# A change to a kernel

A Trainium2 kernel in raw Bass. Each change is traced through the code before it is run; then its result is given, and at the end why.

## The kernel

This version passes the check below. Parts that the changes do not touch are left out, as marked.

~~~python
from contextlib import ExitStack
import concourse.bass as bass
from concourse import mybir
from concourse.alu_op_type import AluOpType as ALU
ACT = mybir.ActivationFunctionType
AX = mybir.AxisListType
F32 = mybir.dt.float32
BF16 = mybir.dt.bfloat16
I32 = mybir.dt.int32
U16 = mybir.dt.uint16
P = 128
U = 16
BIG = float(1 << 20)
EPS = 1e-5
class Phase(ExitStack):
# ... lines 16 to 23 left out
    def sem(self, name):
        self.sems.append(self.nc.alloc_semaphore(f"{name}_{self.number}"))
        return self.sems[-1]
# ... lines 27 to 32 left out
def loop(eng, turns, body):
    body(0, True)
    with eng.Fori(1, turns) as i:
        body(i, False)
def pairs(eng, n, body):
    with eng.Fori(0, n // 2) as i:
# ... lines 39 to 44 left out
class Shapes:
    def __init__(s, n, d, edges, experts, hid0, gin_hid, hid1):
        s.N, s.D, s.E, s.X = n, d, edges, experts
        s.H0, s.HG, s.H1 = hid0, gin_hid, hid1
        s.NB = -(-n // P)
        s.LAST = n - (s.NB - 1) * P
        s.PP = max(p for p in range(1, P + 1) if edges % p == 0)
        s.EP = edges // s.PP
        bound = (edges + s.NB * (P - 1)) // P
        s.NT = -(-bound // U) * U
        s.R = 9
        s.NW = -(-((edges + s.NB * (2 * P - 1)) // (2 * P)) // s.R) * s.R
        s.MT = -(-((2 * n + experts * (P - 1)) // P) // 4) * 4
        s.ROW = d + 1
def constants(nc, sh, c, ctx):
    sb = lambda n, s, t: ctx.enter_context(nc.sbuf_tensor(n, s, t))
# ... lines 61 to 70 left out
    with Phase(nc) as x:
        rowi = x.enter_context(nc.sbuf_tensor("rowi", [P, P], I32))
        parti = x.enter_context(nc.sbuf_tensor("parti", [P, 1], I32))
# ... lines 74 to 77 left out
        def _(g):
            g.iota(rowi[:, :], [[1, P]], base=0, channel_multiplier=0).then_inc(iota_done, 1)
            g.iota(parti[:, :], [[1, 1]], base=0, channel_multiplier=1).then_inc(iota_done, 1)
# ... lines 81 to 94 left out
def edges(nc, sh, c, dram, src, dst, weight, x):
    NB, EP, PP, NT, D = sh.NB, sh.EP, sh.PP, sh.NT, sh.D
    FAR = float(1 << 18)
    tiles, size = (NT, sh.NW), (P, 2 * P)
    with Phase(nc) as cx:
        sb = lambda n, s, t: cx.enter_context(nc.sbuf_tensor(f"e_{n}", s, t))
        ps = lambda n, s: cx.enter_context(nc.psum_tensor(f"e_{n}", s, F32))
        sem = lambda n: cx.sem(f"e_{n}")
        rec = c.edge_rec
# ... lines 104 to 110 stand in the diff
        one, junk = sb("one", [P, EP], BF16), sb("junk", [P, 2, EP], BF16)
        pick = sb("pick", [P, 2 * NB - 1], BF16)
        rank = sb("rank", [P, P], BF16)
        sel = sb("sel", [NB, 2, NB, P], BF16)
        seen, offs = sb("seen", [NB, EP], F32), sb("offs", [NB, EP], F32)
        highi, split = sb("highi", [NB, EP], I32), sb("split", [NB, 2, EP], BF16)
        number, diag = sb("number", [NB, 2], F32), sb("diag", [NB, 2, NB], F32)
        cnt = sb("cnt", [P, NB], F32)
        tot, cum = sb("tot", [P, 2, NB], F32), sb("cum", [P, 2, NB], F32)
        nti = sb("nti", [P, 2, NB], I32)
        meta = sb("meta", [P, 2, 4, NB], F32)
        first = sb("first", [P, NB], F32)
        near = sb("near", [P, 2, EP], F32)
# ... lines 124 to 126 left out
        ti, tf = sb("ti", [P, NT], I32), sb("tf", [P, NT], F32)
        past = sb("past", [NB, 2, NT + NB], F32)
        startf, lenf = sb("startf", [P, 2, NT], F32), sb("lenf", [P, NT], F32)
# ... lines 130 to 135 left out
        names = ("filled", "d_in", "s_in", "w_in", "x_in", "iota_done", "marked", "counted", "made", "split_done", "numbered",
                 "totals", "meta_done", "cols", "past_done", "spread", "ranked", "nearer", "tallied", "begun", "capped", "fell", "befores",
                 "step", "recs", "copied", "stored", "st_done", "mv_done", "sd_done", "shifted", "norm_done", "hi_done",
                 "rest_done", "mid_done", "low_done", "scanned")
        (filled, d_in, s_in, w_in, x_in, iota_done, marked, counted, made, split_done, numbered, totals, meta_done, cols,
         past_done, spread, ranked, nearer, tallied, begun, capped, fell, befores, step, recs, copied, stored, st_done, mv_done, sd_done,
# ... lines 142 to 144 left out
        def _(s):
            s.dma_start(dk[0:PP, 0:EP], dst.rearrange("(p t) -> p t", t=EP)).then_inc(d_in, 16)
            s.dma_start(c.x[:, 0:NB - 1, :], x[0:(NB - 1) * P, :].rearrange("(b p) d -> p b d", p=P)).then_inc(x_in, 16)
            s.wait_ge(capped, 1)
            with nc.allow_non_contiguous_dma(reason="one key of each partition"):
                s.dma_start(dk[0:PP - 1, EP:EP + 1],
                            dst[EP:PP * EP].rearrange("(p t) -> p t", t=EP)[:, 0:1]).then_inc(d_in, 16)
            s.wait_ge(filled, 2)
            s.dma_start(c.x[0:sh.LAST, NB - 1, :], x[(NB - 1) * P:sh.N, :]).then_inc(x_in, 16)
            for z in range(2):
                s.dma_start(dram.spread[sh.E + z * P:sh.E + (z + 1) * P, :], padrow[:, :]).then_inc(stored, 16)
            s.dma_start(dram.rec[sh.E:sh.E + P, :], padrec[:, :]).then_inc(stored, 16)
            s.wait_ge(recs, 1)
            s.wait_ge(copied, 3)
            s.dma_start(dram.rec[0:sh.E, :].rearrange("(p t) f -> p (t f)", t=EP),
                        rec[0:PP, :, :].rearrange("p t f -> p (t f)")).then_inc(stored, 16)
            s.wait_ge(stored, 64)
        @block.gpsimd
        def _(g):
# ... lines 164 to 167 left out
            g.iota(ti[:, :], [[1, NT]], base=0, channel_multiplier=0).then_inc(iota_done, 1)
            def low(b):
                g.wait_ge(mid_done, b + 1)
                g.tensor_tensor(c.xs[:, b, 2, :], rest[:, b % 2, :], c.xs[:, b, 1, :], ALU.subtract).then_inc(low_done, 1)
            for b in range(NB):
# ... lines 173 to 175 left out
                g.tensor_tensor(rest[:, b % 2, :], c.xn[:, b, :], c.xs[:, b, 0, :], ALU.subtract).then_inc(rest_done, 1)
# ... lines 177 to 180 left out
        def _(v):
# ... lines 182 to 185 left out
            v.memset(dk[:, EP:EP + 1], 1 << 20).then_inc(capped, 1)
            v.memset(pick[:, :], 0.0)
            v.memset(c.start[1][:, :], 0)
            v.memset(c.blkno[1][:, :], 0)
# ... lines 190 to 192 left out
            for k in range(2):
                if k == 0:
                    v.wait_ge(d_in, 32)
                    after(v.tensor_scalar(blk[0:PP, 0, :], dk[0:PP, 0:EP], 7, None, ALU.logical_shift_right))
# ... lines 197 to 199 left out
                for b in range(NB):
                    v.tensor_scalar(hot(k, b), blk[0:PP, k, :], float(b), None, ALU.is_equal).then_inc(marked, 1)
            v.wait_ge(counted, 2)
            v.tensor_tensor_scan(seen[:, :], one[0:NB, :], psR[0:NB, 1, 0:EP], 0.0, ALU.mult, ALU.add).then_inc(scanned, 1)
            v.tensor_reduce(number[:, 0:1], psR[0:NB, 0, 0:EP], AX.X, ALU.add).then_inc(scanned, 1)
            v.wait_ge(scanned, 2)
            after(v.tensor_tensor(offs[:, :], seen[:, :], psR[0:NB, 1, 0:EP], ALU.subtract))
# ... lines 207 to 210 left out
            v.tensor_scalar(diag[:, 1, :], c.ident[0:NB, 0:NB], seen[:, EP - 1:EP], None, ALU.mult).then_inc(numbered, 1)
# ... lines 212 to 232 left out
            def nearest(b):
                v.wait_ge(ranked, b + 1)
                a, w = near[0:PP, b % 2, :], psR[0:PP, b % 2, 0:EP]
# ... lines 236 to 285 left out
            def table(k):
# ... lines 287 to 290 left out
                v.tensor_scalar(c.base[k][:, :], psB[:, k, 0:m], 128.0, None, ALU.mult)
                v.tensor_copy(c.order[k][:, 2:], psB[:, k, m:m + NB])
                if k == 0:
                    blkno, start = c.blkno[0][:, :], c.start[0][:, :]
                else:
                    rows = lambda tab: tab.rearrange("p (t u) -> p t u", u=U)
                    blkno, start = (rows(tab[1][:, :])[:, :, 0:sh.R] for tab in (c.blkno, c.start))
                    v.tensor_copy(rows(c.blkno[1][:, :])[:, 1:NB, sh.R], psB[:, 1, m:m + NB - 1])
                turns = lambda tab: tab if k == 0 else tab.rearrange("p (t r) -> p t r", r=sh.R)
                v.tensor_copy(blkno, turns(psB[:, k, 0:m]))
                v.wait_ge(begun, k + 1)
                v.tensor_scalar(start, turns(startf[:, k, 0:m]), float(sh.E), None, ALU.min)
            table(0)
            after(v.tensor_tensor(lenf[:, :], psL[:, 0:NT], startf[:, 0, :], ALU.subtract))
            v.tensor_scalar(c.skip[:, :], lenf[:, :], c.part[:, 0:1], BIG, ALU.is_le, ALU.mult)
            nearest(18)
            nearest(19)
            table(1)
# ... lines 309 to 311 left out
            v.scalar_tensor_tensor(rec[0:PP, :, 3], near[0:PP, 0, :], 0.0, near[0:PP, 1, :], ALU.add, ALU.min).then_inc(recs, 1)
            after(v.tensor_tensor(falls[0:PP, :], dk[0:PP, 0:EP], dk[0:PP, 1:EP + 1], ALU.is_gt))
            v.tensor_reduce(fallsum[0:PP, :], falls[0:PP, :], AX.X, ALU.add).then_inc(fell, 1)
            v.wait_ge(befores, 1)
            v.tensor_copy(c.fall_count[:, :], psT[:, NB:NB + 1])
            v.scalar_tensor_tensor(c.before_dst[:, :], psT[:, 0:NB], -1.0, meta[:, 0, 1, :], ALU.add, ALU.add)
# ... lines 318 to 361 left out
        def _(a):
            a.dma_start(sk[0:PP, :], src.rearrange("(p t) -> p t", t=EP)).then_inc(s_in, 16)
            a.dma_start(wt[0:PP, :], weight.rearrange("(p t) -> p t", t=EP)).then_inc(w_in, 16)
# ... lines 365 to 368 left out
            a.copy(rec[0:PP, :, 0], sk[0:PP, :]).then_inc(copied, 1)
            a.wait_ge(d_in, 32)
            a.copy(rec[0:PP, :, 1], dk[0:PP, 0:EP]).then_inc(copied, 1)
            a.wait_ge(w_in, 16)
            a.copy(rec[0:PP, :, 2], wt[0:PP, :]).then_inc(copied, 1)
            def count(b):
# ... lines 375 to 377 left out
                a.activation(junk[0:PP, b % 2, :], hot(0, b), ACT.Copy, accum_out=cnt[0:PP, b:b + 1]).then_inc(tallied, 1)
# ... lines 379 to 385 left out
            for b in range(NB + 2):
# ... lines 387 to 389 left out
                if 1 <= b <= NB:
                    a.wait_ge(norm_done, b)
                    a.copy(c.xs[:, b - 1, 0, :], c.xn[:, b - 1, :]).then_inc(hi_done, 1)
                if b >= 2:
                    a.wait_ge(rest_done, b - 1)
                    a.copy(c.xs[:, b - 2, 1, :], rest[:, b % 2, :]).then_inc(mid_done, 1)
def order_records(nc, sh, c, dram):
    NB, EP, PP = sh.NB, sh.EP, sh.PP
    with Phase(nc) as cx:
        sb = lambda n, s, t: cx.enter_context(nc.sbuf_tensor(f"or_{n}", s, t))
        block_of = sb("block", [PP, EP], I32)
        hot = sb("hot", [PP, EP], U16)
# ... lines 402 to 428 left out
        def _(g):
            falls = g.alloc_register("po_falls")
            g.load([falls], c.fall_count[0:1, 0:1])
            with g.If_ne(falls, 0):
                g.wait_ge(placed, 1)
                def column(t, first):
# ... lines 435 to 438 left out
                    g.tensor_copy(row[:, :], flat(c.edge_rec[0:PP, w, :])).then_inc(taken, 1)
# ... lines 440 to 444 left out
                g.wait_ge(sent, 16 * EP)
# ... lines 446 to 448 left out
def spread_rows(nc, sh, c, dram, w0, b0):
    D, NB, NT, ROW = sh.D, sh.NB, sh.NT, sh.ROW
    KC, turns = D // P, NT // U
    assert turns == NB + 1
    with Phase(nc) as cx:
        sb = lambda n, s, t: cx.enter_context(nc.sbuf_tensor(n, s, t))
        ps = lambda n, s, t: cx.enter_context(nc.psum_tensor(n, s, t))
        sem = lambda n: cx.sem(n)
# ... lines 457 to 460 left out
        hot = sb("hot1", [P, U, P], BF16)
# ... lines 462 to 477 left out
        def _(s):
# ... lines 479 to 481 left out
            def turn(i, first):
                at = windows_of(nc, s, regs, c.start[0], i, sh.E)
                for j in range(U):
                    if not first:
                        s.wait_ge(key_done, U * i + j - U + 1)
                    s.dma_start(c.rec[:, bass.ds(U * i + j, 1), :],
                                dram.rec[bass.ds(at[j], P), :].rearrange("(p o) f -> p o f", o=1)).then_inc(rec_in[j], 16)
            loop(s, turns, turn)
        @block.vector
        def _(v):
            def turn(i, first):
                for j in range(U):
# ... lines 494 to 501 left out
                    v.tensor_tensor(place[:, j:j + 1], c.rec[:, w, 3], c.skip[:, w], ALU.add).then_inc(key_done, 1)
# ... lines 503 to 519 left out
        def _(t):
            regs = [t.alloc_register(f"pe_b{j}") for j in range(U)]
            def turn_pair(i, first, h):
                for j in (h, h + 1):
# ... lines 524 to 526 left out
                    t.transpose(psH[:, j % 2, 0:P], hot[:, j, :], c.identb[:, :]).then_inc(turned, 1)
# ... lines 528 to 564 left out
        def _(a):
# ... lines 566 to 571 left out
            def scale_pair(i, h):
                for j in (h, h + 1):
                    a.wait_ge(rows_done, U * i + j + 1)
                    a.wait_ge(key_done, U * i + j + 1)
                    a.activation(pay[:, j, 0:D], psG[:, j % 2, 0:D], ACT.Copy,
                                 scale=c.rec[:, bass.ds(U * i + j, 1), 2]).then_inc(pay_done, 1)
# ... lines 578 to 602 left out
def reduce_net(nc, sh, c, dram, w0):
    D, NB, ROW, R = sh.D, sh.NB, sh.ROW, sh.R
    KC, B, T = D // P, 5, 3
    turns = sh.NW // R
    with Phase(nc) as cx:
        sb = lambda n, s, t: cx.enter_context(nc.sbuf_tensor(f"r_{n}", s, t))
        ps = lambda n, s: cx.enter_context(nc.psum_tensor(f"r_{n}", s, F32))
        sem = lambda n: cx.sem(f"r_{n}")
        rows = sb("rows", [P, R, 2, ROW], F32)
        krel, hot = sb("krel", [P, R, 2], F32), sb("hot", [P, R, 2, P], F32)
# ... lines 613 to 619 left out
        (cleared, w_in, counted, keyed, ready, summed, added, picked, turned, nT_done, down, new, st_done, mv_done, sd_done,
         rs_done, normed, total) = (sem(n) for n in names)
# ... lines 622 to 635 left out
        def _(s):
            regs = [s.alloc_register(f"sp_r{j}") for j in range(U)]
            def turn(i):
                s.load(regs, c.start[1][0:1, bass.ds(i * U, U)])
                at = [s.snap(r, min_val=0, max_val=sh.E) for r in regs[0:R]]
                for j in range(R):
                    if not (isinstance(i, int) and i == 0):
                        s.wait_ge(summed, R * i + j - R + 1)
                    s.dma_start(rows[:, j, :, :].rearrange("p o f -> p (o f)"),
                                dram.spread[bass.ds(at[j], 2 * P), :].rearrange("(p o) f -> p (o f)", o=2)).then_inc(row_in[j], 16)
# ... lines 646 to 649 left out
        def _(g):
            reg, ahead = g.alloc_register("po_r"), g.alloc_register("po_r2")
            g.memset(c.agg[:, 10:20, 0:2 * D], 0.0).then_inc(cleared, 1)
            g.memset(c.colsum[:, :], 0.0).then_inc(total, 1)
            def keys(i, z):
# ... lines 655 to 659 left out
                base = c.base[1][:, bass.ds(R * i + z, T)].rearrange("p (t o) -> p t o", o=1).to_broadcast([P, T, 2])
                g.tensor_tensor(krel[:, z:z + T, :], rows[:, z:z + T, :, D], base, ALU.subtract).then_inc(keyed, 1)
            def pick(i):
# ... lines 663 to 666 left out
                g.tensor_tensor(nin[:, :], flat(c.agg[:, b, 0:D]), flat(c.agg[:, b, D:2 * D]), ALU.add).then_inc(picked, 1)
# ... lines 668 to 673 left out
            def collect(i):
                b = block_of(g, reg, i)
                g.wait_ge(normed, i)
# ... lines 677 to 728 left out
        def _(a):
            ahead = a.alloc_register("ac_r2")
            nil = c.zero[:, 0:D].rearrange("p (o q) -> p o q", o=1).to_broadcast([P, 2 * (NB - 20), D])
            a.copy(c.agg[:, 20:NB, 0:2 * D].rearrange("p b (h q) -> p (b h) q", q=D), nil).then_inc(cleared, 1)
# ... lines 733 to 735 left out
            def norm(i):
# ... lines 737 to 740 left out
                a.activation(flat(c.xn[:, b, :]), flat(c.x[:, b, :]), ACT.Identity, bias=shift[:, 0:1],
                             scale=rs[:, 0:1]).then_inc(normed, 1)
# ... lines 743 to 748 left out
        def _(v):
            regs = [v.alloc_register(f"ve_r{j}") for j in range(U)]
            reg = v.alloc_register("ve_rb")
            v.memset(c.agg[:, 0:10, 0:2 * D], 0.0).then_inc(cleared, 1)
# ... lines 753 to 755 left out
            def mark(i, z):
# ... lines 757 to 761 left out
                v.tensor_tensor(hot[:, z:z + T, :, :].rearrange("p t o k -> p (t o) k"), row, key, ALU.is_equal).then_inc(ready, 1)
# ... lines 763 to 826 left out
        r.c, r.sh = c, sh
# ... lines 828 to 842 left out
    X = val.shape[-1]
# ... lines 844 to 853 left out
def route0(nc, sh, c, wr, br):
    D, X = sh.D, sh.X
    KC = D // P
    cap = float(-(-sh.N * 5 // (4 * X)))
    with Phase(nc) as cx:
        sb = lambda n, s, t: cx.enter_context(nc.sbuf_tensor(n, s, t))
        ps = lambda n, s, t: cx.enter_context(nc.psum_tensor(n, s, t))
        sem = lambda n: cx.sem(n)
        wrt = sb("wr", [P, KC, X], F32)
        brt = sb("br", [P, X], F32)
# ... lines 864 to 868 left out
        hot = [sb(f"r_hot{q}", [P, 1, X], F32) for q in range(2)]
# ... lines 870 to 881 left out
        def _(s):
            s.dma_start(wrt[:, :, :], wr.rearrange("(k p) n -> p k n", p=P)).then_inc(w_in, 16)
            s.dma_start(brt[:, :], br.partition_broadcast(P)).then_inc(w_in, 16)
# ... lines 885 to 939 left out
def ffn0(nc, sh, c, table, w1, b1, w2, b2, gamma, beta, eps1):
    D, NB, X, H = sh.D, sh.NB, sh.X, sh.H0
    KC, HC = D // P, H // P
    F, W = 2 * HC, 2 * P
# ... lines 944 to 946 left out
    with Phase(nc) as cx:
        sb = lambda n, s, t: cx.enter_context(nc.sbuf_tensor(f"f_{n}", s, t))
        ps = lambda n, s: cx.enter_context(nc.psum_tensor(f"f_{n}", s, F32))
        sem = lambda n: cx.sem(f"f_{n}")
        w1t, b1t = sb("w1", [P, KC, 2 * H], F32), sb("b1", [P, F], F32)
        w2t, b2t = sb("w2", [P, F, D], F32), sb("b2", [P, 2, D], F32)
        g_t, be_t = sb("gamma", [P, D], F32), sb("beta", [P, 1, D], F32)
        scale = sb("scale", [P, 2], F32)
        xT, hT = sb("xT", [P, 2, KC, W], F32), sb("hT", [P, 2, F, W], F32)
# ... lines 956 to 969 left out
        def _(sp):
# ... lines 971 to 983 left out
            sp.dma_start(g_t[:, :], gamma.partition_broadcast(P)).then_inc(g_in, 16)
            sp.dma_start(be_t[:, 0, :], beta.partition_broadcast(P)).then_inc(g_in, 16)
            sp.dma_start(scale[:, 0:1], eps1.partition_broadcast(P)).then_inc(eps_in, 16)
            for lo, hi in groups:
                sp.wait_ge(normed, 2 * hi)
                sp.dma_start(table[lo * P:hi * P, :].rearrange("(b p) d -> p b d", p=P), c.agg[:, lo:hi, 0:D]).then_inc(stored, 16)
            sp.wait_ge(stored, 16 * G)
# ... lines 991 to 1045 left out
        def _(a):
# ... lines 1047 to 1066 left out
            def norms(z):
                lo, hi = groups[z]
                a.wait_ge(ready, z + 1)
                for b in range(lo, hi):
                    a.activation(c.agg[:, b, 0:D], c.x[:, b, :], ACT.Identity, bias=shift[:, b:b + 1],
                                 scale=c.rs[:, b:b + 1]).then_inc(normed, 1)
                    a.activation(c.xn[:, b, :], c.x[:, b, :], ACT.Identity, bias=shift1[:, b:b + 1],
                                 scale=rs1[:, b:b + 1]).then_inc(normed, 1)
# ... lines 1075 to 1157 left out
class Gather:
    def __init__(m, nc, cx, c, sh, name, table, F, sums):
        sb = lambda n, s, t: cx.enter_context(nc.sbuf_tensor(f"{name}_{n}", s, t))
        sem = lambda n: cx.sem(f"{name}_{n}")
        m.c, m.sh, m.table, m.F, m.sums = c, sh, table, F, sums
        m.H, m.B = U // 2, 4
        m.turns = sh.NT // U
        m.rows = sb("grows", [P, U, F], F32)
        m.hot = sb("hot", [P, U, P], F32)
        m.idx = sb("idx", [P, U], I32)
# ... lines 1168 to 1177 left out
    def issue(m, g):
        def turn(i, first):
            for j in range(U):
                if not first:
                    g.wait_ge(m.summed, U * i + j - U + 1)
                if j % m.H == 0:
                    g.wait_ge(m.ready, 2 * i + j // m.H + 1)
                tick(g, m.ticks)
                g.indirect_dma_start(m.rows[:, j, :], None, m.table,
                                     bass.IndirectOffsetOnAxis(ap=m.idx[:, j:j + 1], axis=0)).then_inc(m.row_in[j], 16)
        loop(g, m.turns, turn)
    def window(m, t, i, j):
        if j % m.H == 0:
            t.wait_ge(m.ready, 2 * i + j // m.H + 1)
# ... lines 1192 to 1194 left out
        t.matmul(m.psA[:, j % m.B, 0:m.F], m.hot[:, j, :], m.rows[:, j, :], start=True, stop=True).then_inc(m.summed, 1)
    def prepare(m, v, i, h):
        H, c = m.H, m.c
        w = bass.ds(U * i + H * h, H)
        if not (isinstance(i, int) and i == 0):
            v.wait_ge(m.summed, U * i - U + H * h + H)
        v.tensor_copy(m.idx[:, H * h:H * h + H], c.idx[:, w])
        key = c.krel[:, w].rearrange("p (h o) -> p h o", o=1).to_broadcast([P, H, P])
        row = m.psK[:, 0:P].rearrange("p (o k) -> p o k", o=1).to_broadcast([P, H, P])
        v.tensor_tensor(m.hot[:, H * h:H * h + H, :], row, key, ALU.is_equal).then_inc(m.ready, 1)
# ... lines 1205 to 1211 left out
    def turns_of(m, eng, turn):
# ... lines 1213 to 1215 left out
        with eng.Fori(3, m.turns) as i:
            turn(i)
def gather_gin1(nc, sh, c, table, table2, w1a, b1a, w1b, b1b, w2a, eps2):
    D, NB, H = sh.D, sh.NB, sh.HG
    KC, HC = D // P, H // P
    with Phase(nc) as cx:
        sb = lambda n, s, t: cx.enter_context(nc.sbuf_tensor(f"g1_{n}", s, t))
        ps = lambda n, s: cx.enter_context(nc.psum_tensor(f"g1_{n}", s, F32))
        sem = lambda n: cx.sem(f"g1_{n}")
        m = Gather(nc, cx, c, sh, "g1", table, D, c.xn)
        wa, wb, wc = sb("wa", [P, KC, H], F32), sb("wb", [P, HC, H], F32), sb("wc", [P, HC, H], F32)
        ba, bb = sb("ba", [P, HC], F32), sb("bb", [P, HC], F32)
        scale = sb("scale", [P, 2], F32)
        xin = sb("xin", [P, D], F32)
        xT, h1T, h2T = sb("xT", [P, D], F32), sb("h1T", [P, H], F32), sb("h2T", [P, H], F32)
        out = sb("out", [P, H], F32)
# ... lines 1232 to 1235 left out
        down, out_done, kept, stored = (sem(n) for n in ("down", "out_done", "kept", "stored"))
        block = cx.enter_context(nc.Block())
        @block.sync
        def _(s):
            reg = s.alloc_register("sp_g1")
            with nc.allow_non_contiguous_dma(reason="a few hundred biases"):
                s.dma_start(wa[:, :, :], w1a.rearrange("(k p) n -> p k n", p=P)).then_inc(w_in, 16)
                s.dma_start(ba[:, :], b1a.rearrange("(h p) -> p h", p=P)).then_inc(w_in, 16)
                s.dma_start(wb[:, :, :], w1b.rearrange("(k p) n -> p k n", p=P)).then_inc(w_in, 16)
                s.dma_start(bb[:, :], b1b.rearrange("(h p) -> p h", p=P)).then_inc(w_in, 16)
                s.dma_start(wc[:, :, :], w2a.rearrange("(k p) n -> p k n", p=P)).then_inc(w_in, 16)
                s.dma_start(scale[:, 0:1], eps2.partition_broadcast(P)).then_inc(eps_in, 16)
            def store(i):
                s.load([reg], c.order[0][0:1, bass.ds(i, 1)])
                blk = s.snap(reg, min_val=0, max_val=NB - 1)
                s.wait_ge(out_done, i - 1)
                s.dma_start(table2[bass.ds(blk * P, P), :], out[:, :]).then_inc(stored, 16)
            with s.Fori(2, NB + 2) as i:
                store(i)
            s.wait_ge(stored, 16 * NB)
# ... lines 1256 to 1259 left out
        def _(t):
# ... lines 1261 to 1277 left out
            def second(i, h):
                if h == 0:
                    t.wait_ge(act1, i - 1)
                for k in range(HC):
                    ins = t.matmul(ps2[:, h * P:(h + 1) * P], wb[:, k, h * P:(h + 1) * P], h1T[:, k * P:(k + 1) * P],
                                   start=(k == 0), stop=(k == HC - 1))
                if h == HC - 1:
                    ins.then_inc(up2, 1)
            def third(i, z):
# ... lines 1287 to 1289 left out
                for k in (2 * z, 2 * z + 1):
                    ins = t.matmul(psO[:, :], h2T[:, k * P:(k + 1) * P], wc[:, k, :], start=(k == 0), stop=(k == HC - 1))
# ... lines 1292 to 1313 left out
        def _(a):
# ... lines 1315 to 1317 left out
            def network(i):
                a.load([reg], c.order[0][0:1, bass.ds(i, 1)])
# ... lines 1320 to 1325 left out
                for h in range(HC):
# ... lines 1327 to 1329 left out
                for h in range(HC):
# ... lines 1331 to 1333 left out
                if not (isinstance(i, int) and i == 2):
                    a.wait_ge(stored, 16 * i - 32)
                a.copy(out[:, :], psO[:, :]).then_inc(out_done, 1)
                a.activation(flat(c.agg[:, bass.ds(blk, 1), :]), psO[:, :], ACT.Copy, scale=scale[:, 1:2]).then_inc(kept, 1)
            network(2)
            with a.Fori(3, NB + 2) as i:
# ... lines 1340 to 1347 left out
def gather_sums(v, m, regs, after=None, late=None, finish=None):
    def turn(i):
        m.prepare(v, i, 0)
        if not (isinstance(i, int) and i == 0):
            for j in range(m.H, U):
                m.add(v, regs, i - 1, j)
        v.load(regs, m.c.blkno[0][0:1, bass.ds(i * U, U)])
# ... lines 1355 to 1359 left out
        for j in range(m.H):
# ... lines 1361 to 1366 left out
        late()
    turn(2)
    turn(3)
    with v.Fori(4, m.turns) as i:
        turn(i)
    for j in range(m.H, U):
        m.add(v, regs, m.turns - 1, j)
    if after:
# ... lines 1375 to 1381 stand in the diff
        sb = lambda n, s, t: cx.enter_context(nc.sbuf_tensor(f"g2_{n}", s, t))
# ... lines 1383 to 1398 stand in the diff
            with nc.allow_non_contiguous_dma(reason="a few hundred biases"):
                s.dma_start(w[:, :, :], w2b.rearrange("(k p) n -> p k n", p=P)).then_inc(w_in, 16)
                s.dma_start(bh[:, :], b2a.rearrange("(h p) -> p h", p=P)).then_inc(w_in, 16)
                s.dma_start(bo[:, :], b2b.rearrange("(o n) -> o n", o=1)).then_inc(w_in, 16)
                s.dma_start(wgt[:, :, :], wg.rearrange("(k p) n -> p k n", p=P)).then_inc(w_in, 16)
                s.dma_start(bgt[:, :], bg.rearrange("(o n) -> o n", o=1)).then_inc(w_in, 16)
            reg = s.alloc_register("sp_g2")
            def store(i):
                s.load([reg], c.order[0][0:1, bass.ds(i, 1)])
# ... lines 1408 to 1416 stand in the diff
        @block.tensor
        def _(t):
            reg = t.alloc_register("pe_g2")
            t.sem_inc(act, 1)
            t.sem_inc(normed, 1)
            t.sem_inc(noted, 1)
            def rows_in(i):
                if isinstance(i, int) and i == 2:
# ... lines 1425 to 1427 left out
                for k in range(HC):
                    ins = t.transpose(psT[:, k * P:(k + 1) * P], hin[:, k * P:(k + 1) * P], c.ident[:, :])
                ins.then_inc(turned, 1)
            def last(i, z):
                if z == 0:
                    t.wait_ge(act, i)
                    t.wait_ge(normed, i - 1)
                else:
                    t.load([reg], c.order[0][0:1, bass.ds(i, 1)])
                    blk = t.snap(reg, min_val=0, max_val=NB - 1)
                for k in (2 * z, 2 * z + 1):
                    t.matmul(psO[:, 0:D], hT[:, k * P:(k + 1) * P], w[:, k, :], start=(k == 0), stop=False)
                if z:
                    t.matmul(psO[:, 0:D], c.ones[0:1, :], bo[:, :], start=False, stop=False)
                    t.matmul(psO[:, 0:D], c.ident[:, :], flat(c.x[:, bass.ds(blk, 1), :]), start=False,
                             stop=True).then_inc(down, 1)
            def turn_pay(i):
                t.wait_ge(normed, i)
                t.wait_ge(noted, i - 1)
                for k in range(KC):
                    ins = t.transpose(psX[:, k * P:(k + 1) * P], pay[:, k * P:(k + 1) * P], c.ident[:, :])
                ins.then_inc(payed, 1)
            def score(i):
                t.wait_ge(payT_done, i - 1)
                for k in range(KC):
                    t.matmul(psX[:, D:D + X], payT[:, k * P:(k + 1) * P], wgt[:, k, :], start=(k == 0), stop=False)
                t.matmul(psX[:, D:D + X], c.ones[0:1, :], bgt[:, :], start=False, stop=True).then_inc(scored, 1)
# ... lines 1455 to 1476 left out
        def _(a):
# ... lines 1478 to 1480 left out
            def keep(i):
                a.load([ahead], c.order[0][0:1, bass.ds(i, 1)])
# ... lines 1483 to 1488 left out
            def norm(i):
                a.wait_ge(shifted, i - 1)
                if not (isinstance(i, int) and i == 2):
                    a.wait_ge(payed, i - 2)
                    a.wait_ge(stored, 16 * i - 32)
                a.activation(pay[:, :], psO[:, 0:D], ACT.Identity, bias=shift[:, 0:1], scale=rs[:, 0:1]).then_inc(normed, 1)
            def lift(i):
                a.wait_ge(payed, i - 1)
                a.copy(payT[:, :], psX[:, 0:D]).then_inc(payT_done, 1)
            def note(i):
                a.load([own], c.order[0][0:1, bass.ds(i, 1)])
                blk = a.snap(own, min_val=0, max_val=NB - 1)
                a.wait_ge(scored, i - 1)
                a.copy(flat(c.lg[:, bass.ds(blk, 1), :]), psX[:, D:D + X]).then_inc(noted, 1)
            def network(i):
                a.load([reg], c.order[0][0:1, bass.ds(i, 1)])
                blk = a.snap(reg, min_val=0, max_val=NB - 1)
                a.wait_ge(m.added, U * i)
                a.copy(hin[:, :], flat(c.agg[:, bass.ds(blk, 1), :])).then_inc(picked, 1)
# ... lines 1508 to 1516 left out
                for h in range(HC):
                    ins = a.activation(hT[:, h * P:(h + 1) * P], psT[:, h * P:(h + 1) * P], ACT.Relu, bias=bh[:, h:h + 1])
# ... lines 1519 to 1523 left out
            with a.Fori(4, NB + 2) as i:
# ... lines 1525 to 1532 left out
        def _(v):
            regs = [v.alloc_register(f"ve_g2_{j}") for j in range(U)]
            def after(i):
                v.wait_ge(down, i - 1)
                v.bn_stats(st[:, :], psO[:, 0:D]).then_inc(st_done, 1)
                v.wait_ge(st_done, i - 1)
                tick(v, m.ticks)
                v.bn_aggr(mv[:, :], st[:, :]).then_inc(mv_done, 1)
            def finish(i):
                v.wait_ge(sd_done, i - 1)
                v.reciprocal(rs[:, :], sd[:, :]).then_inc(rs_done, 1)
# ... lines 1544 to 1550 stand in the diff
        ps = lambda n, s, t: cx.enter_context(nc.psum_tensor(n, s, t))
        sem = lambda n: cx.sem(n)
        S = [P, NB, X]
        cop, key = sb("x_cop", S, F32), sb("x_key", S, F32)
        hot = [sb(f"x_hot{q}", S, F32) for q in range(2)]
        down = sb("x_down", S, F32)
        best = sb("x_best", [P, NB, 2], F32)
        tmp = sb("x_tmp", [P, NB, 1], F32)
        wts = sb("x_wts", [P, NB, 2], F32)
# ... lines 1560 to 1562 left out
        nti = sb("x_nti", [P, X], I32)
        place = sb("x_place", [P, 2, NB, 1], F32)
        placei = sb("x_placei", [P, 2, NB], I32)
# ... lines 1566 to 1575 left out
        numi = sb("x_numi", [P, NB], I32)
        tno, tni = sb("x_tno", [P, MT], F32), sb("x_tni", [P, MT], I32)
# ... lines 1578 to 1581 left out
        names = ("x_b_in", "x_step", "x_marked", "x_ranked", "x_to_exp", "x_exp", "x_iota")
        stored = sem("x_stored")
        b_in, step, marked, ranked, to_exp, exp_done, iota_done = (sem(n) for n in names)
        e_in = sem("x_e_in")
        laned, owned, tiled, numbered = sem("x_laned"), sem("x_owned"), sem("x_tiled"), sem("x_numbered")
        half = (0, NB // 2 + 1, NB)
        block = cx.enter_context(nc.Block())
        @block.sync
        def _(s):
# ... lines 1591 to 1605 stand in the diff
            g.iota(numi[:, :], [[P, NB]], base=1, channel_multiplier=1).then_inc(iota_done, 1)
            g.iota(tni[:, :], [[1, MT]], base=0, channel_multiplier=0).then_inc(iota_done, 1)
            for z in range(4):
                q, lo, hi = z // 2, half[z % 2], half[z % 2 + 1]
                g.wait_ge(tiled, z + 1)
                nb = num[:, lo:hi].rearrange("p (b o) -> p b o", o=1).to_broadcast([P, hi - lo, MT])
                g.tensor_tensor(slots[:, q, lo:hi, 0, :], tiles[:, lo:hi, :], nb, ALU.mult).then_inc(numbered, 1)
        @block.tensor
# ... lines 1614 to 1631 left out
        def _(v):
# ... lines 1633 to 1644 left out
            top_two(v, after, c.lg[:, :, :], [h[:, :, :] for h in hot], key[:, :, :], tmp[:, :, :], best[:, :, :],
# ... lines 1646 to 1649 left out
            after(v.tensor_tensor(key[:, :, :], hot[0][:, :, :], hot[1][:, :, :], ALU.add))
# ... lines 1651 to 1671 left out
            for q in range(2):
                after(v.tensor_tensor(cop[:, :, :], hot[q][:, :, :], first[:, :, :], ALU.mult))
# ... lines 1674 to 1679 left out
                if q == 0:
                    v.wait_ge(stored, 32)
# ... lines 1682 to 1706 left out
def experts1(nc, sh, c, dram, out):
    D, X, H, MT = sh.D, sh.X, sh.H1, sh.MT
    KC, HC = D // P, H // P
    R = 4
    with Phase(nc) as cx:
        sb = lambda n, s, t: cx.enter_context(nc.sbuf_tensor(n, s, t))
        ps = lambda n, s, t: cx.enter_context(nc.psum_tensor(n, s, t))
        sem = lambda n: cx.sem(n)
        rows = sb("e_rows", [P, R, D], F32)
        xT = sb("e_xT", [P, 2, D], F32)
        w1 = sb("e_w1", [P, 2, KC, H], F32)
        hT = sb("e_hT", [P, 2, H], F32)
# ... lines 1719 to 1728 left out
        def tiles(eng, body):
            for j in range(R):
                body(j, j, j == 0)
            with eng.Fori(1, MT // R - 1) as i:
# ... lines 1733 to 1739 left out
        def _(t):
# ... lines 1741 to 1761 left out
            def second_product(n, j, e):
                if not (isinstance(n, int) and n < 2):
                    t.wait_ge(biased, n - 1)
                for q in range(2):
                    t.wait_ge(act, 2 * n + q + 1)
                    for k in range(4):
                        f = 4 * q + k
                        ins = t.matmul(psY[:, j % 2, 0:D], hT[:, j % 2, f * P:(f + 1) * P], c.e2[:, bass.ds(e, 1), f, :],
                                   start=(f == 0), stop=(f == HC - 1))
# ... lines 1771 to 1784 left out
        def _(a):
# ... lines 1786 to 1791 left out
            def tile(n, j, first):
# ... lines 1793 to 1798 left out
                for q in range(2):
                    a.wait_ge(up, 2 * n + q + 1)
                    for f in range(4 * q, 4 * q + 4):
                        ins = a.activation(hT[:, j % 2, f * P:(f + 1) * P], psH[:, q, (f % 4) * P:(f % 4 + 1) * P],
                                           ACT.Gelu, bias=c.eb1[:, bass.ds(e, 1), f])
# ... lines 1804 to 1808 left out
        def _(v):
            ahead, own = v.alloc_register("ve_ahead"), v.alloc_register("ve_own")
            def stage(n, j):
# ... lines 1812 to 1816 left out
                v.tensor_copy(w1[:, j % 2, :, :].rearrange("p k h -> p (k h)"),
                              c.e1[:, bass.ds(e, 1), :, :].rearrange("p o k h -> p (o k h)")).then_inc(w1_done, 1)
# ... lines 1819 to 1838 left out
        def _(g):
            def fetch(n):
                if n >= R:
                    g.wait_ge(xturn, n - R + 1)
                g.indirect_dma_start(rows[:, n % R, :], None, dram.tok,
# ... lines 1844 to 1858 left out
def program(nc, x, src, dst, weight, gw, gb, wr, br, f1, fb1, f2, fb2, gamma, beta, w1a, b1a, w1b, b1b, w2a, b2a,
            w2b, b2b, eps1, eps2, wg, bg, ew1, eb1, ew2, eb2, out):
    sh = Shapes(x.shape[0], x.shape[1], src.shape[0], wr.shape[1], f1.shape[2], w1a.shape[1], ew1.shape[2])
    c, dram = Names(), Names()
    def scratch(name, shape, dt):
        return nc.dram_tensor(name, shape, dt, kind="Internal").ap()
    dram.rec = scratch("records", [sh.E + P, 4], F32)
    dram.spread = scratch("spread_rows", [sh.E + 2 * P, sh.ROW], F32)
    dram.tok = scratch("tokens", [sh.NB * P, sh.D], F32)
    dram.t1 = scratch("table1", [sh.NB * P, sh.D], F32)
    dram.t2 = scratch("table2", [sh.NB * P, sh.HG], F32)
    with ExitStack() as ctx:
        sb = lambda n, s, t: ctx.enter_context(nc.sbuf_tensor(n, s, t))
        constants(nc, sh, c, ctx)
        c.x = sb("x", [P, sh.NB, sh.D], F32)
        c.mv = sb("mv_x", [P, sh.NB, 2], F32)
        c.st = sb("st_x", [P, sh.NB, 6], F32)
        c.rs = sb("rs_x", [P, sh.NB], F32)
        c.gate = sb("gate0", [P, 2], F32)
        c.expert = sb("expert0", [P, 2], I32)
        c.colsum = sb("colsum", [P, sh.D], F32)
        c.lg = sb("logits", [P, sh.NB, sh.X], F32)
        c.tile_expert = sb("tile_expert", [P, 1 + sh.MT], I32)
# ... lines 1882 to 1921 stand in the diff
        'L1_gnn_W1b', 'L1_gnn_b1b', 'L1_gnn_W2a', 'L1_gnn_b2a', 'L1_gnn_W2b', 'L1_gnn_b2b', 'L1_gnn_eps1',
        'L1_gnn_eps2', 'L1_ffn_Wg', 'L1_ffn_bg', 'L1_ffn_W1', 'L1_ffn_b1', 'L1_ffn_W2', 'L1_ffn_b2']
def kernel(**inputs):
    import numpy as np
    import concourse.bacc as bacc
    from concourse.bass_utils import run_bass_kernel_spmd
    nc = bacc.Bacc("TRN2", target_bir_lowering=False, num_devices=1)
    arrays, args = {}, []
# ... lines 1930 to 1938 left out
~~~

## The check

Each version is built for the chip and then run in the instruction-level simulator with its race detector on. The run must end, and the outputs must be finite and agree with the reference within bounds. A version can fail by a data race, a semaphore race, a deadlock, NaN or inf, wrong values, a read of memory that it has not written, or a refusal by the build. The simulator fills memory that was never written with NaN and refuses most reads of bytes that still belong to an earlier tile.

## Change 1, to the kernel above

~~~diff
--- before.py
+++ after.py
@@ -104,7 +104,8 @@
         dk, sk = sb("dk", [P, EP + 1], I32), sb("sk", [P, EP], I32)
         blk = sb("blk", [P, 2, EP], I32)
         wt = sb("wt", [P, EP], F32)
-        hot1 = sb("hot", [P, NB, EP], BF16)
+        over = NB * 3 * D // 2
+        hot1 = c.room[:, over:over + NB * EP // 2].bitcast(BF16).rearrange("p (b t) -> p b t", b=NB)
         early = c.xs[:, :, :, :].rearrange("p b q d -> p (b q d)")
         hot = lambda k, b: hot1[0:PP, b, :] if k else early[0:PP, b * EP:(b + 1) * EP]
         falls, fallsum = sb("falls", [P, EP], F32), sb("fallsum", [P, 1], F32)
@@ -1375,7 +1376,7 @@
         for i in (m.turns - 1, m.turns):
             after(i)
             finish(i)
-def gather_gin2(nc, sh, c, dram, table, b2a, w2b, b2b, wg, bg):
+def gather_gin2(nc, sh, c, dram, table, b2a, w2b, b2b, wg, bg, ew1):
     D, NB, H, X = sh.D, sh.NB, sh.HG, sh.X
     HC, KC = H // P, D // P
     with Phase(nc) as cx:
@@ -1383,16 +1384,18 @@
         ps = lambda n, s: cx.enter_context(nc.psum_tensor(f"g2_{n}", s, F32))
         sem = lambda n: cx.sem(f"g2_{n}")
         m = Gather(nc, cx, c, sh, "g2", table, H, c.agg)
-        w, bh, bo = sb("w", [P, HC, D], F32), sb("bh", [P, HC], F32), sb("bo", [1, D], F32)
+        free = c.room[:, NB * H:NB * H + HC * D + 2 * H]
+        w = free[:, 0:HC * D].rearrange("p (k d) -> p k d", k=HC)
+        hin, hT = free[:, HC * D:HC * D + H], free[:, HC * D + H:HC * D + 2 * H]
+        bh, bo = sb("bh", [P, HC], F32), sb("bo", [1, D], F32)
         wgt, bgt = sb("wg", [P, KC, X], F32), sb("bg", [1, X], F32)
         st, mv, sd, rs, shift = (sb(n, [P, f], F32) for n, f in (("st", 6), ("mv", 2), ("sd", 1), ("rs", 1), ("shift", 1)))
         pay, payT = sb("pay", [P, D], F32), sb("payT", [P, D], F32)
-        hin, hT = sb("hin", [P, H], F32), sb("hT", [P, H], F32)
         psT, psO, psX = ps("psT", [P, 512]), ps("psO", [P, 512]), ps("psX", [P, 512])
         names = ("w_in", "picked", "turned", "act", "down", "kept", "st_done", "mv_done", "sd_done", "rs_done", "shifted",
-                 "normed", "payed", "payT_done", "scored", "noted", "stored")
+                 "normed", "payed", "payT_done", "scored", "noted", "stored", "e_in")
         (w_in, picked, turned, act, down, kept, st_done, mv_done, sd_done, rs_done, shifted, normed, payed, payT_done,
-         scored, noted, stored) = (sem(n) for n in names)
+         scored, noted, stored, e_in) = (sem(n) for n in names)
         block = cx.enter_context(nc.Block())
         @block.sync
         def _(s):
@@ -1408,9 +1411,13 @@
                 blk = s.snap(reg, min_val=0, max_val=NB - 1)
                 s.wait_ge(normed, i)
                 s.dma_start(dram.tok[bass.ds(blk * P, P), :], pay[:, :]).then_inc(stored, 16)
-            with s.Fori(2, NB + 2) as i:
+            for e in range(X):
+                store(e + 2)
+                s.dma_start(c.e1[:, e, :, :], ew1[e, :, :].rearrange("(k p) n -> p k n", p=P)).then_inc(e_in, 16)
+            with s.Fori(X + 2, NB + 2) as i:
                 store(i)
             s.wait_ge(stored, 16 * NB)
+            s.wait_ge(e_in, 16 * X)
         @block.gpsimd
         def _(g):
             m.issue(g)
@@ -1544,7 +1551,7 @@
                 v.wait_ge(rs_done, i - 1)
                 v.scalar_tensor_tensor(shift[:, :], mv[:, 0:1], -1.0, rs[:, :], ALU.mult, ALU.mult).then_inc(shifted, 1)
             gather_sums(v, m, regs, after, lambda: v.wait_ge(w_in, 80), finish)
-def gate1(nc, sh, c, dram, eb1, eb2, ew1, ew2, out):
+def gate1(nc, sh, c, dram, eb1, eb2, ew2, out):
     D, NB, X, MT = sh.D, sh.NB, sh.X, sh.MT
     with Phase(nc) as cx:
         sb = lambda n, s, t: cx.enter_context(nc.sbuf_tensor(n, s, t))
@@ -1591,15 +1598,13 @@
             s.dma_start(out[0:(NB - 1) * P, :].rearrange("(b p) d -> p b d", p=P), c.x[:, 0:NB - 1, :]).then_inc(stored, 16)
             s.dma_start(out[(NB - 1) * P:sh.N, :], c.x[0:sh.LAST, NB - 1, :]).then_inc(stored, 16)
             for e in range(X):
-                s.dma_start(c.e1[:, e, :, :], ew1[e, :, :].rearrange("(k p) n -> p k n", p=P)).then_inc(e_in, 16)
-            for e in range(X):
                 s.dma_start(c.e2[:, e, :, :], ew2[e, :, :].rearrange("(h p) n -> p h n", p=P)).then_inc(e_in, 16)
             s.dma_start(c.eb[:, :], eb2.rearrange("e n -> (e n)").partition_broadcast(P)).then_inc(b_in, 16)
             s.wait_ge(b_in, 16)
             with nc.allow_non_contiguous_dma(reason="the biases as columns"):
                 for e in range(X):
                     s.dma_start(c.eb1[:, e, :], eb1[e, :].rearrange("(f p) -> p f", p=P)).then_inc(e_in, 16)
-            s.wait_ge(e_in, 48 * X)
+            s.wait_ge(e_in, 32 * X)
             s.wait_ge(stored, 32)
         @block.gpsimd
         def _(g):
@@ -1882,40 +1887,41 @@
         c.tok_at = sb("token_from", [P, sh.MT], I32)
         c.tok_to = sb("token_to", [P, sh.MT], I32)
         c.tok_w = sb("token_weight", [P, sh.MT], F32)
+        c.e2 = sb("e2", [P, sh.X, sh.H1 // P, sh.D], F32)
+        room = c.e2[:, :, :, :].rearrange("p x h d -> p (x h d)")
+        ROOM = sh.X * sh.H1 // P * sh.D
+        c.room = room
+        c.agg = room[:, 0:sh.NB * sh.HG].rearrange("p (b f) -> p b f", b=sh.NB)
+        c.xs = room[:, 0:sh.NB * 3 * sh.D // 2].bitcast(BF16).rearrange("p (b q d) -> p b q d", b=sh.NB, q=3)
+        tables = room[:, ROOM - 3 * sh.NT:ROOM].rearrange("p (q t) -> p q t", q=3)
+        c.krel, c.idx, blkno0 = tables[:, 0, :], tables[:, 1, :].bitcast(I32), tables[:, 2, :].bitcast(I32)
+        order0 = sb("order0", [P, sh.NB + 2], I32)
         with ExitStack() as low:
             sl = lambda n, s, t: low.enter_context(nc.sbuf_tensor(n, s, t))
             c.xn = sl("xn", [P, sh.NB, sh.D], F32)
-            with ExitStack() as windows:
-                sw = lambda n, s, t: windows.enter_context(nc.sbuf_tensor(n, s, t))
-                c.start = [sw(f"start{k}", [P, n], I32) for k, n in enumerate((sh.NT, sh.NB * U))]
-                c.base = [sw(f"base{k}", [P, n], F32) for k, n in enumerate((sh.NT, sh.NW))]
-                c.blkno = [sw(f"blkno{k}", [P, n], I32) for k, n in enumerate((sh.NT, sh.NB * U))]
-                c.order = [sw(f"order{k}", [P, sh.NB + 2], I32) for k in range(2)]
-                c.skip = sw("skip", [P, sh.NT], F32)
-                c.idx = sw("idx_w", [P, sh.NT], I32)
-                c.krel = sw("krel", [P, sh.NT], F32)
-                c.rec = sw("rec_w", [P, sh.NT, 4], F32)
-                with nc.sbuf_tensor("xs", [P, sh.NB, 3, sh.D], BF16) as xs:
-                    c.xs = xs
-                    with ExitStack() as early:
-                        se = lambda n, s, t: early.enter_context(nc.sbuf_tensor(n, s, t))
-                        c.edge_rec = se("edge_rec", [P, sh.EP, 4], F32)
-                        c.fall_count = se("fall_count", [P, 1], I32)
-                        c.before_dst = se("before_dst", [P, sh.NB], F32)
-                        edges(nc, sh, c, dram, src, dst, weight, x)
-                        order_records(nc, sh, c, dram)
-                    spread_rows(nc, sh, c, dram, gw, gb)
-                c.agg = sw("agg", [P, sh.NB, sh.HG], F32)
-                reduce_net(nc, sh, c, dram, gw)
-                route0(nc, sh, c, wr, br)
-                ffn0(nc, sh, c, dram.t1, f1, fb1, f2, fb2, gamma, beta, eps1)
-                gather_gin1(nc, sh, c, dram.t1, dram.t2, w1a, b1a, w1b, b1b, w2a, eps2)
-                gather_gin2(nc, sh, c, dram, dram.t2, b2a, w2b, b2b, wg, bg)
+            c.start = [sl(f"start{k}", [P, n], I32) for k, n in enumerate((sh.NT, sh.NB * U))]
+            c.base = [sl(f"base{k}", [P, n], F32) for k, n in enumerate((sh.NT, sh.NW))]
+            c.blkno = [blkno0, sl("blkno1", [P, sh.NB * U], I32)]
+            c.order = [order0, sl("order1", [P, sh.NB + 2], I32)]
+            c.skip = sl("skip", [P, sh.NT], F32)
+            c.rec = sl("rec_w", [P, sh.NT, 4], F32)
+            with ExitStack() as early:
+                se = lambda n, s, t: early.enter_context(nc.sbuf_tensor(n, s, t))
+                c.edge_rec = se("edge_rec", [P, sh.EP, 4], F32)
+                c.fall_count = se("fall_count", [P, 1], I32)
+                c.before_dst = se("before_dst", [P, sh.NB], F32)
+                edges(nc, sh, c, dram, src, dst, weight, x)
+                order_records(nc, sh, c, dram)
+            spread_rows(nc, sh, c, dram, gw, gb)
+            reduce_net(nc, sh, c, dram, gw)
+            route0(nc, sh, c, wr, br)
+            ffn0(nc, sh, c, dram.t1, f1, fb1, f2, fb2, gamma, beta, eps1)
+            gather_gin1(nc, sh, c, dram.t1, dram.t2, w1a, b1a, w1b, b1b, w2a, eps2)
+        c.e1 = sb("e1", [P, sh.X, sh.D // P, sh.H1], F32)
+        gather_gin2(nc, sh, c, dram, dram.t2, b2a, w2b, b2b, wg, bg, ew1)
         c.eb = sb("eb", [P, sh.X * sh.D], F32)
         c.eb1 = sb("eb1", [P, sh.X, sh.H1 // P], F32)
-        c.e1 = sb("e1", [P, sh.X, sh.D // P, sh.H1], F32)
-        c.e2 = sb("e2", [P, sh.X, sh.H1 // P, sh.D], F32)
-        gate1(nc, sh, c, dram, eb1, eb2, ew1, ew2, out)
+        gate1(nc, sh, c, dram, eb1, eb2, ew2, out)
         experts1(nc, sh, c, dram, out)
 _INS = ['x', 'src', 'dst', 'edge_weight', 'L0_gnn_weight', 'L0_gnn_bias', 'L0_ffn_Wr', 'L0_ffn_br', 'L0_ffn_W1',
         'L0_ffn_b1', 'L0_ffn_W2', 'L0_ffn_b2', 'L0_ffn_gamma', 'L0_ffn_beta', 'L1_gnn_W1a', 'L1_gnn_b1a',
~~~

### Trace

1. Hunks in order.
 - `edges`: `hot1` leaves its own tile for `c.room[:, over:over + NB * EP // 2]`, viewed as BF16.
 - `gather_gin2`: `w`, `hin`, `hT` become slices of `c.room` from column `NB * H`. A semaphore `e_in` is added. SP loads `c.e1` between eight unrolled stores.
 - `gate1`: the `ew1` loads go, and its wait falls from `48 * X` to `32 * X`.
 - `program`: `c.e2` is allocated first. `c.agg`, `c.xs`, `krel`, `idx`, `blkno[0]` become views of it, and `order0` gets its own tile. `c.e1` is allocated after `low` closes and before `gather_gin2`.

2. Sizes. The input shapes are not printed, so they are inferred. `for k in (2 * z, 2 * z + 1)` and `psT [P, 512]` give HG = 512. `f = 4 * q + k` gives H1/P = 8. `c.agg[:, 10:20, 0:2 * D]` and the merge `p b (h q) -> p (b h) q` fit D = 256. `assert turns == NB + 1` fixes NT = 16(NB+1). A consistent set is N = 3000, E = 48000, X = 8: NB = 24, PP = 128, EP = 375, bound = (48000+3048)//128 = 398, NT = 400 = 16·25. These are used below as likely values.

3. Layout of `room` in fp32 columns. ROOM = 8·8·256 = 16384. `xs` is 0..24·3·256/2 = 9216. `agg` is 0..12288. `hot1` is 9216..9216+4500 = 13716, and 4500 words give 9000 BF16 = 24·375, so the rearrange divides exactly. `free` is 12288..12288+1024+1024 = 14336. `tables` start at 16384−1200 = 15184. No view meets `tables`, and `free` begins exactly where `agg` ends.

4. Does `hot1` meet another user in `edges`? `hot(0, b)` lives in `early`, which is `xs`: the last piece ends at 24·375 = 9000 BF16, inside its 18432. `hot(1, b)` begins past `xs`. The splits `c.xs[:, b, 0..2, :]` overwrite only `early`, an overlap that exists in the old version under the same `hot` lambda. `table(0)` writes `blkno` at 15984..16384. No new pair of accesses appears in this phase.

5. Does `agg` overlay live `xs` data? `reduce_net` clears `c.agg` with `g.memset(c.agg[:, 10:20, ...])`, `a.copy(c.agg[:, 20:NB, ...])` and `v.memset(c.agg[:, 0:10, ...])`. The printed readers of `xs` are in `edges` and, presumably, `spread_rows`, each in its own `Phase` with its own `Block`. In the old code `xs` was released by its `with` before `agg` was allocated, so ordering was already needed across that phase end. The end of `Phase` is left out, so its exact barrier is not visible; the code reuses tiles across phases everywhere. All three clears together cover blocks 0..23 and 512 columns, so no stale BF16 bits of `xs` or `hot1` are seen as sums.

6. Do `krel`, `idx`, `blkno[0]`, `order[0]` survive to `gather_gin2`, whose allocation now comes after `low` is closed? `prepare` reads `c.idx[:, w]` and `c.krel[:, w]`; `gather_sums` loads `m.c.blkno[0]`; the stores load `c.order[0]`. The first three sit in `room`, at 15184 and up, and `order0` is taken with `sb` from the outer context. `c.x`, `c.lg`, `c.agg` are outer too. What died is `xn`, `start`, `base`, `blkno1`, `order1`, `skip` and `rec`. In the printed lines of `gather_gin2` none of these is named; its gather is built with `c.agg` as sums where `gather_gin1` used `c.xn`. Lines 1483 to 1488 are left out.

7. Does `e1` land on bytes still in use? It takes the space of `xn` and the window tables and, being larger than these, also space above them that `gather_gin1`'s own tiles had. `gather_gin1` ends with SP's `s.wait_ge(stored, 16 * NB)` and its block; the `xn` sums are consumed by its network before those stores. The first `e1` DMA is issued only after `store(2)`, itself behind `s.wait_ge(normed, 2)`. That needs gather and network work of the new phase, so the load starts well inside it.

8. The SP loop by hand. `t.sem_inc(normed, 1)` makes the base 1. e = 0: `store(2)` waits normed ≥ 2, met by `norm(2)`; the DMA adds 16 to `stored`; then `e1[:, 0]` adds to `e_in`. e = 7: `store(9)`. Then `Fori(10, 26)` runs 10..25. The stores number 8 + 16 = 24 = NB, so `s.wait_ge(stored, 384)` is met exactly.

9. Can the `e1` traffic deadlock `norm`? `norm(i)` waits `stored` ≥ 16i−32; for i = 3 that is 16, the first store. SP does not wait on `e_in` before the end, so it cannot hold a store back other than by bandwidth. Only one store is in flight: `store(i+1)` needs `norm(i+1)`, which needs `store(i)` landed. The Trainium skill's DMA page warns that a shared semaphore with two DMAs in flight can pass early; `stored` stays single-flight, and `e_in` is waited only at its total of 128, which only all eight loads can reach. No semaphore race follows.

10. `hin`, `hT` and `w` as views. `a.copy(hin[:, :], ...)`, `t.transpose(..., hin[:, k * P:...])`, `hT[:, k * P:...]` and `w[:, k, :]` keep shapes [P,512], [P,512] and [P,4,256]. Producers are unchanged: the DMA with `w_in`, ScalarE with `picked` and `act`. The five `w_in` DMAs still total 80, as `late` waits. The `w` load starts at once and writes 12288..13312, last used by `hot1` in `edges`, phases earlier.

11. `gate1`. e2 gives 8·16 and eb1 8·16, 256 = 32·8, so the wait agrees with its increments. The e2 load overwrites all of `room`, including `agg` and `tables`; no printed line of `gate1` or `experts1` reads them, and `gather_gin2` is closed before. `experts1` reads `c.e1`, complete after `s.wait_ge(e_in, 16 * X)`.

12. Space in `gather_gin2`: x 24576, room 65536, e1 65536, `grows` 32768, `hot` 8192, `pay` and `payT` 2048, `bo` 1024, about 500 of small tiles: 200180 bytes. Persistent small tiles (colsum 1024, lg 768, st 576, mv 192, token and expert tables about 900, order0 104, constants of a few KiB) bring it to about 207000 against the SBUF page's approximate 208 KiB = 212992. It fits with a small margin, which explains moving `w`, `hin`, `hT`.

13. Space in `ffn0` grows by 65536 − 49152 − 4800, about 11.6 KB. With x, room, xn at 114688, the `low` tables near 15240 and persistents near 7000, about 137000 is held. H0 is not printed: at H0 = 512 the printed tiles of the phase need about 40 KB. At 1024 the printed tiles need `w1` 16384, `w2` 16384, `xT` 4096, `hT` 32768 and about 4200 more, 73.8 KB, giving near 211 KB with them alone. That is the tightest place. The total cannot be formed, so it stays a risk and not a finding.

14. Legality of views. The views keep dim 0 as partitions and only split the free dimension, which agrees with the rule in the Trainium skill's SBUF page that partitions come from dim 0 alone. BF16 views start at word-aligned columns. Dynamic slices on views, such as `c.agg[:, bass.ds(blk, 1), :]`, match the use of `bass.ds` on the `.ap()` of `dram.rec`.

15. Weighing. No ordering, count or lifetime fault was found. The riskiest new access is the `e1` load over the former `xn`; it closes on `low` ending after `gather_gin1` and on the phase's `s.wait_ge(stored, 16 * NB)`. The remaining risk is SBUF space in `ffn0`, a refusal by the build. The forecast is a pass.

Verdict before the run: it passes the check (chance of passing: 77 in 100).

### Result

The version passed the check. It also gave the right result on a Trainium2 chip.

## Why change 1 passed

A near version was refused by the build:

~~~text
AssertionError: ran out of SBUF while allocating tensor g2_w (dt.float32[128, 4, 256]); need 4096B, have 2080B (base=227264, top=229344)
  line 1939, in kernel: program(nc, *args, out)
  line 1918, in program: gather_gin2(nc, sh, c, dram, dram.t2, b2a, w2b, b2b, wg, bg, ew1)
  line 1387, in gather_gin2: w, bh, bo = sb("w", [P, HC, D], F32), sb("bh", [P, HC], F32), sb("bo", [1, D], F32)
  line 1383, in <lambda>: sb = lambda n, s, t: cx.enter_context(nc.sbuf_tensor(f"g2_{n}", s, t))
~~~

From that version to this one:

~~~diff
--- before.py
+++ after.py
@@ -1385,9 +1385,11 @@
         sem = lambda n: cx.sem(f"g2_{n}")
         m = Gather(nc, cx, c, sh, "g2", table, H, c.agg)
-        w, bh, bo = sb("w", [P, HC, D], F32), sb("bh", [P, HC], F32), sb("bo", [1, D], F32)
+        free = c.room[:, NB * H:NB * H + HC * D + 2 * H]
+        w = free[:, 0:HC * D].rearrange("p (k d) -> p k d", k=HC)
+        hin, hT = free[:, HC * D:HC * D + H], free[:, HC * D + H:HC * D + 2 * H]
+        bh, bo = sb("bh", [P, HC], F32), sb("bo", [1, D], F32)
         wgt, bgt = sb("wg", [P, KC, X], F32), sb("bg", [1, X], F32)
         st, mv, sd, rs, shift = (sb(n, [P, f], F32) for n, f in (("st", 6), ("mv", 2), ("sd", 1), ("rs", 1), ("shift", 1)))
         pay, payT = sb("pay", [P, D], F32), sb("payT", [P, D], F32)
-        hin, hT = sb("hin", [P, H], F32), sb("hT", [P, H], F32)
         psT, psO, psX = ps("psT", [P, 512]), ps("psO", [P, 512]), ps("psX", [P, 512])
         names = ("w_in", "picked", "turned", "act", "down", "kept", "st_done", "mv_done", "sd_done", "rs_done", "shifted",
@@ -1888,10 +1890,11 @@
         c.e2 = sb("e2", [P, sh.X, sh.H1 // P, sh.D], F32)
         room = c.e2[:, :, :, :].rearrange("p x h d -> p (x h d)")
+        ROOM = sh.X * sh.H1 // P * sh.D
         c.room = room
         c.agg = room[:, 0:sh.NB * sh.HG].rearrange("p (b f) -> p b f", b=sh.NB)
         c.xs = room[:, 0:sh.NB * 3 * sh.D // 2].bitcast(BF16).rearrange("p (b q d) -> p b q d", b=sh.NB, q=3)
-        c.idx = sb("idx_w", [P, sh.NT], I32)
-        c.krel = sb("krel", [P, sh.NT], F32)
-        blkno0, order0 = sb("blkno0", [P, sh.NT], I32), sb("order0", [P, sh.NB + 2], I32)
+        tables = room[:, ROOM - 3 * sh.NT:ROOM].rearrange("p (q t) -> p q t", q=3)
+        c.krel, c.idx, blkno0 = tables[:, 0, :], tables[:, 1, :].bitcast(I32), tables[:, 2, :].bitcast(I32)
+        order0 = sb("order0", [P, sh.NB + 2], I32)
         with ExitStack() as low:
             sl = lambda n, s, t: low.enter_context(nc.sbuf_tensor(n, s, t))
~~~

The easiest place to break was SBUF space in `gather_gin2`, where `c.e1` is now live beside `c.e2`, `c.x` and the gather's rows.

The near version still took `w`, `hin` and `hT` with `sb` and kept `krel`, `idx_w` and `blkno0` as own tiles. Its message says `g2_w` needs 4096 B and has 2080 B. The rule, from the message: a tile must fit between `base` and `top`.

Two groups of lines cure this. `tables = room[:, ROOM - 3 * sh.NT:ROOM]` frees 12·NT bytes, 4800 at the inferred NT = 400, raising the space there to 6880. `free = c.room[:, NB * H:NB * H + HC * D + 2 * H]` removes 4096 for `w` and 4096 for `hin` and `hT`. At least 3228 remains to allocate: `bo` 1024, `pay` and `payT` 2048, small tiles 156. The second group alone leaves 3228 against 2080; the first alone leaves 11420 against 6880 (neither was run).

The borrowed columns are idle: at the inferred shapes `agg` ends at 12288, `free` spans 12288 to 14336, `tables` starts at 15184, and `hot1` is used only in `edges`.

The trace in hindsight. The forecast was right. Steps 3, 10 and 12 decided it: disjoint views, their unchanged producers, and the space in `gather_gin2`.

Step 13 is false in "That is the tightest place". The near version allocated `ffn0` within 229344, so moving the tables leaves it at most 229344 − 12·NT. `gather_gin2` now peaks at no less than 227264 − 12·NT + 3228 = 230492 − 12·NT, at least 1148 more. Step 15 repeats it.

Step 12's "208 KiB = 212992" follows the SBUF page, while the message prints top=229344; likely its base counts the scratch, which is not printed.

Step 2 inferred shapes; the message confirms HC = 4 and D = 256. Steps 5 and 6 rested partly on left-out lines. The pass settles the space doubt, and the chip run gave the right result.

To carry over. When a buffer's load is moved into an earlier phase, add up that phase's live tiles against the allocator's limit; for tiles turned into views of a buffer not yet loaded, check that their columns are disjoint from every view live then.
